# A change to a kernel

A Trainium2 kernel in raw Bass. Each change is traced through the code before it is run; then its result is given, and at the end why.

## The inputs

The reference program's inputs, by name, type and shape:

~~~text
x: float32 [16, 128, 256]
ctx_2048: float32 [16, 128, 256]
mask_BxS2_bk0: bool [16, 128]
L0_xattn_wq: float32 [256, 256]
L0_xattn_bq: float32 [256]
L0_xattn_wkv: float32 [512, 256]
L0_xattn_bkv: float32 [512]
L0_xattn_wp: float32 [256, 256]
L0_xattn_bp: float32 [256]
L0_ffn_attn_norm_w: float32 [256]
L0_ffn_q_w: float32 [2048, 256]
L0_ffn_k_w: float32 [512, 256]
L0_ffn_v_w: float32 [512, 256]
L0_ffn_o_w: float32 [256, 2048]
L0_ffn_q_norm_w: float32 [128]
L0_ffn_k_norm_w: float32 [128]
L0_ffn_ffn_norm_w: float32 [256]
L0_ffn_gate_w: float32 [8, 256]
L0_ffn_wg: float32 [8, 176, 256]
L0_ffn_wu: float32 [8, 176, 256]
L0_ffn_wd: float32 [8, 256, 176]
L1_ffn_w_gate: float32 [1024, 256]
L1_ffn_w_up: float32 [1024, 256]
L1_ffn_w_down: float32 [256, 1024]
L1_ffn_subln_weight: float32 [1024]
L2_xattn_q_w: float32 [256, 256]
L2_xattn_q_b: float32 [256]
L2_xattn_k_w: float32 [256, 256]
L2_xattn_k_b: float32 [256]
L2_xattn_v_w: float32 [256, 256]
L2_xattn_v_b: float32 [256]
L2_xattn_k_img_w: float32 [256, 256]
L2_xattn_k_img_b: float32 [256]
L2_xattn_v_img_w: float32 [256, 256]
L2_xattn_v_img_b: float32 [256]
L2_xattn_o_w: float32 [256, 256]
L2_xattn_o_b: float32 [256]
L2_xattn_norm_q_w: float32 [256]
L2_xattn_norm_k_w: float32 [256]
L2_xattn_norm_k_img_w: float32 [256]
L2_ffn_A: float32 [64, 16, 256]
L2_ffn_B: float32 [64, 256, 16]
L2_ffn_W: float32 [256, 256]
L2_ffn_bias: float32 [256]
L3_xattn_Wq: float32 [256, 256]
L3_xattn_bq: float32 [256]
L3_xattn_Wkv: float32 [256, 512]
L3_xattn_bkv: float32 [512]
L3_xattn_Wp: float32 [256, 256]
L3_xattn_bp: float32 [256]
L3_ffn_gate_w: float32 [8, 256]
L3_ffn_expert_gate: float32 [8, 176, 256]
L3_ffn_expert_up: float32 [8, 176, 256]
L3_ffn_expert_down: float32 [8, 256, 176]
L3_ffn_shared_gate: float32 [352, 256]
L3_ffn_shared_up: float32 [352, 256]
L3_ffn_shared_down: float32 [256, 352]
~~~

## The kernel

This version passes the check below. Parts that the changes do not touch are left out, as marked.

~~~python
import itertools
from contextlib import ExitStack
import concourse.bass as bass
from concourse import mybir
F32 = mybir.dt.float32
BF16 = mybir.dt.bfloat16
F16 = mybir.dt.float16
U16 = mybir.dt.uint16
U8 = mybir.dt.uint8
ALU = mybir.AluOpType
ACT = mybir.ActivationFunctionType
X = mybir.AxisListType.X
RMAX = bass.bass_isa.ReduceOp.max
RADD = bass.bass_isa.ReduceOp.add
P = 128
B = 16
D = 256
# ... lines 18 to 20 left out
E, I, ISH = 8, 176, 352
# ... lines 22 to 24 left out
PAIR = 2
# ... lines 26 to 33 left out
W_BIT = dict(wg=DC * F, wu=DC * F, wd=F // P * D, g=F)
W_XATT2 = dict(wq=DC * D, wk=DC * D, wv=DC * D, wo=DC * D, bq=D, bk=D, bv=D, bo=D, nq=D, nk=D)
W_ARROW = dict(a=DC * AR * RR, b=AR * RR // P * D, w=DC * D, bias=D)
# ... lines 37 to 42 stand in the diff
def part(arena, layout, name):
    names = list(layout)
    at = sum(layout[k] for k in names[:names.index(name)])
    return arena[:, at:at + layout[name]]
# ... lines 47 to 103 left out
def hand_on(sp, k, hand):
    for which, dram in hand["next"]:
        sp.dma_start(k["head"][:, which], pair_of(dram, 0)).then_inc(k["first_loaded"], 16)
# ... lines 107 to 113 stand in the diff
def xatt0(nc, k, x_in, x_out, ctx_T, arena, load_next, hand):
    XR, XB, CR = 4, 9, 4
    with ExitStack() as ctx:
        def sb(name, shape, dt=F32):
            return ctx.enter_context(nc.sbuf_tensor("xatt0_" + name, shape, dt))
        def w(name):
            return part(arena, W_XATT0, name)
# ... lines 121 to 126 left out
        S = k["psum"][:, 0:4, :].rearrange("p g (c m) -> p g c m", c=4)
# ... lines 128 to 134 left out
        YB = k["psum"][:, 7, 0:D]
# ... lines 136 to 182 left out
        def _(sp):
# ... lines 184 to 188 left out
            def load_x(t):
# ... lines 190 to 196 left out
                sp.dma_start(x_tile(t), x_in[t]).then_inc(s[f"x_loaded{t % XR}"], 16)
# ... lines 198 to 219 left out
        def _(pool):
# ... lines 221 to 224 left out
            def keep(t):
                x_ready(pool, t)
                if t >= XB:
                    pool.wait_ge(s["y"], t - XB + 1)
                nc.gpsimd.tensor_tensor(xr[:, t % XB], x_tile(t), w("bp"), ALU.add).then_inc(s["kept"], 1)
# ... lines 230 to 235 left out
            def scale_keys():
                pool.wait_ge(s["columns"], 1)
                wk = w("wk").rearrange("p (c d) -> p c d", c=DC)
                nc.gpsimd.tensor_tensor(wk, wk, col[:, 0].unsqueeze(1).to_broadcast([P, DC, D]), ALU.mult).then_inc(s["keys_scaled"], 1)
# ... lines 240 to 250 left out
        def _(act):
# ... lines 252 to 274 left out
            def exp(t):
                act.wait_ge(s["sT_psum"], t + 1)
                nc.scalar.activation(pT[:, :, 0:2], S[:, :, 0:2], ACT.Exp, scale=HD ** -0.5).then_inc(s["exped"], 1)
            def exp_rest(t):
                nc.scalar.activation(pT[:, :, 2:4], S[:, :, 2:4], ACT.Exp, scale=HD ** -0.5).then_inc(s["exped"], 1)
# ... lines 280 to 314 left out
        def _(dve):
# ... lines 316 to 326 left out
            nc.vector.tensor_copy(wide[:], wsm[:, :, 1:2].to_broadcast([P, 2 * DC, P])).then_inc(s["wide"], 1)
# ... lines 328 to 383 left out
            def output(t):
# ... lines 385 to 389 left out
                nc.vector.tensor_tensor(o[:].rearrange("p (h d) -> p h d", h=NH), OG[:, :, 0:HD],
                                        rd[:].unsqueeze(2).to_broadcast([P, NH, HD]), ALU.mult).then_inc(s["o_norm"], 1)
# ... lines 392 to 399 left out
            def residual(t):
# ... lines 401 to 403 left out
                nc.vector.scalar_tensor_tensor(ys[:, t % 2], YB, osm[:, t % 3, 1:2], col[:, 1], ALU.mult, ALU.mult).then_inc(s["y_scaled"], 1)
# ... lines 405 to 418 left out
        def _(pe):
# ... lines 420 to 432 left out
            def scores(t):
                pe.wait_ge(s["qT"], t + 1)
                if t >= 1:
                    pe.wait_ge(s["exped"], 2 * t)
# ... lines 437 to 460 left out
            def attend(t):
                pe.wait_ge(s["exped"], 2 * t + 2)
# ... lines 463 to 565 left out
def gqa(nc, k, x_in, hid_out, arena, load_next, hand):
# ... lines 567 to 572 left out
    with ExitStack() as ctx:
        def sb(name, shape, dt=F32):
            return ctx.enter_context(nc.sbuf_tensor("gqa_" + name, shape, dt))
# ... lines 576 to 583 left out
        S = BIG.rearrange("p b (c m) -> p b c m", c=4)
# ... lines 585 to 650 left out
        def _(pool):
            def causal_mask():
                nc.gpsimd.memset(cmask[:], 0.0).then_inc(s["mask_made"], 1)
                pool.wait_ge(s["mask_made"], 1)
                nc.gpsimd.affine_select(out=cmask[:], in_=cmask[:], compare_op=ALU.is_ge, fill=NEG, base=0,
                                        pattern=[[-1, P]], channel_multiplier=1).then_inc(s["mask_made"], 1)
# ... lines 657 to 821 left out
        def _(pe):
# ... lines 823 to 877 left out
            def attend(t):
                pe.wait_ge(s["v_copied"], t + 1)
                for b in range(4):
# ... lines 881 to 883 left out
                    else:
                        pe.wait_ge(s["shifted"], t * 4 + b + 1)
# ... lines 886 to 908 left out
def moe(nc, k, layout, x_in, src_in, out, arena, load_next, hand, ternary=None):
# ... lines 910 to 918 left out
    with ExitStack() as ctx:
        def sb(name, shape, dt=F32):
            return ctx.enter_context(nc.sbuf_tensor(("moe0_" if first else "moe3_") + name, shape, dt))
# ... lines 922 to 931 left out
        YB = k["psum"][:, 7, :]
# ... lines 933 to 939 left out
        tok = sb("tok", [P, PAIR, D])
# ... lines 941 to 965 left out
        def _(sp):
            def load_h(i):
                if i == NI - 1:
                    sp.wait_ge(k["last_stored"], hand["last"])
                if i >= 2:
                    if first:
                        sp.wait_ge(s["tok"], i - 1)
                        sp.wait_ge(s["res"], i - 1)
                    else:
                        sp.wait_ge(s["srcT_psum"], i - 1)
                sp.dma_start(h_pair(i), pair_of(src_in, i)).then_inc(s[f"h_loaded{i % 2}"], 16)
            def load_x(i):
                if i >= XR:
                    sp.wait_ge(s["y"], i - XR + 1)
                sp.dma_start(x_pair(i), pair_of(x_in, i)).then_inc(s[f"x_loaded{i % XR}"], 16)
# ... lines 981 to 988 left out
            for i in range(NI + 2):
# ... lines 990 to 995 left out
                if i == 4 and hand["next"]:
                    sp.wait_ge(s["y"], 1)
                    sp.wait_ge(s["tok"], 1)
                    sp.wait_ge(s["res"], 1)
# ... lines 1000 to 1006 left out
        def _(pool):
            nc.gpsimd.iota(index[:, 0], pattern=[[-1, E]], base=E, channel_multiplier=0, allow_small_or_imprecise_dtypes=True)
            nc.gpsimd.iota(index[:, 1], pattern=[[1, E]], base=1, channel_multiplier=0, allow_small_or_imprecise_dtypes=True).then_inc(s["tables"], 1)
            def residual_in(i):
                x_ready(pool, i)
                if first:
                    h_ready(pool, i)
                    nc.gpsimd.tensor_tensor(flat(x_pair(i)), flat(x_pair(i)), flat(h_pair(i)), ALU.add).then_inc(s["res"], 1)
# ... lines 1015 to 1017 left out
            def rstd(i):
                pool.wait_ge(s["var"], i + 1)
                nc.gpsimd.tensor_tensor(sm[:, 1], sm[:, 0], k["neg_half"][:].to_broadcast([P, PAIR]), ALU.pow).then_inc(s["rstd"], 1)
# ... lines 1021 to 1023 left out
            def combine(i, j):
                pool.wait_ge(s["weights"], i + 1)
                pool.wait_ge(s["h_part"], i * SEQ + (j + 1) * NC)
                hv = h[:, i % 2, j].rearrange("p (e i) -> p e i", i=I)
                nc.gpsimd.tensor_tensor(hv, hv, cw[:, i % 2, j].unsqueeze(2).to_broadcast([P, SETS, I]), ALU.mult).then_inc(s["h_done"], 1)
# ... lines 1029 to 1049 left out
        def _(act):
# ... lines 1051 to 1056 left out
            def exp(i):
                act.wait_ge(s["shifted"], i + 1)
                nc.scalar.activation(flat(rt[:, 1]), flat(rt[:, 0]), ACT.Exp).then_inc(s["exped"], 1)
# ... lines 1060 to 1115 left out
        def _(dve):
# ... lines 1117 to 1142 left out
            def norm(i):
# ... lines 1144 to 1151 left out
                last.then_inc(s["tok"], 1)
            def logits(i):
                L = FB[:, 0:PAIR * E].rearrange("p (j e) -> p j e", j=PAIR)
                dve.wait_ge(s["logit_psum"], i + 1)
                nc.vector.tensor_reduce(sm[:, 3], L, X, ALU.max).then_inc(s["lmax"], 1)
                dve.wait_ge(s["lmax"], i + 1)
                nc.vector.tensor_tensor(rt[:, 0], L, sm[:, 3].unsqueeze(2).to_broadcast([P, PAIR, E]), ALU.subtract).then_inc(s["shifted"], 1)
            def route(i):
# ... lines 1160 to 1162 left out
                dve.wait_ge(s["exped"], i + 1)
# ... lines 1164 to 1199 left out
                nc.vector.tensor_tensor(cw[:, i % 2, :, 0:E], rt[:, 9], wide(sm[:, 10]), ALU.mult).then_inc(s["weights"], 1)
# ... lines 1201 to 1208 left out
            def residual(i):
                dve.wait_ge(s["y_psum"], (i + 1) * PAIR)
                if first:
                    dve.wait_ge(s["res"], i + 1)
                if i >= 2:
                    dve.wait_ge(s[f"stored{i % 2}"], i // 2 * 16)
                nc.vector.tensor_tensor(flat(y[:, i % 2]), YB, flat(x_pair(i)), ALU.add).then_inc(s["y"], 1)
# ... lines 1216 to 1265 left out
        def _(pe):
# ... lines 1267 to 1269 left out
            def turn_src(i):
                h_ready(pe, i)
                if i >= 1:
                    pe.wait_ge(s["shifted"], i)
# ... lines 1274 to 1285 left out
            def turn_tok(i):
                pe.wait_ge(s["tok"], i + 1)
                if first and i >= 1:
                    pe.wait_ge(s["shifted"], i)
# ... lines 1290 to 1294 left out
            def logits(i):
# ... lines 1296 to 1299 left out
                last.then_inc(s["logit_psum"], 1)
            def gate_up(i, q):
# ... lines 1302 to 1307 left out
                for bank, wt, sem in ((GB, wg, "g_psum"), (UB, wu, "u_psum")):
# ... lines 1309 to 1332 left out
            for i in range(NI + 2):
# ... lines 1334 to 1336 left out
                for j in range(PAIR):
# ... lines 1338 to 1361 left out
                    if not first and front and j == 0:
                        turn_tok(i)
                    if back:
# ... lines 1365 to 1371 stand in the diff
    WORDS = DC * XI + 2 * D
    STRIDE = B * P
    GROUPS = [(0, 6), (6, 12), (12, B)]
    SHARED_CHUNKS = [(0, P), (P, P), (2 * P, ISH - 2 * P)]
    RR_, YR = 8, 4
    blocks_at = 11
    with ExitStack() as ctx:
        def sb(name, shape, dt=F32):
            return ctx.enter_context(nc.sbuf_tensor("moe3_" + name, shape, dt))
        def w(name):
            return part(arena, W_MOE3, name)
# ... lines 1383 to 1389 stand in the diff
            kept_stored0 kept_stored1 kept_stored2 kept_stored3
            gathered0 gathered1 gathered2 gathered3 first_added y stored0 stored1 stored2 stored3""")
        GB = k["psum"][:, 0, 0:ISH]
# ... lines 1393 to 1404 left out
        YB = k["psum"][:, 7, D:2 * D]
        before = sb("before", [P, P], BF16)
# ... lines 1407 to 1409 left out
        count = sb("count", [P, NB])
        cum = sb("cum", [P, len(GROUPS) + 1, E], BF16)
        xk = sb("xk", [P, B, D])
        ht = sb("ht", [P, 2, PAIR, D])
        srcT = sb("srcT", [P, PAIR, DC, P])
# ... lines 1415 to 1421 stand in the diff
        pick = sb("pick", [P, 2, B, E])
        sel = sb("sel", [P, B, E], BF16)
# ... lines 1424 to 1430 stand in the diff
        bs = sb("bs", [P, 4, NB])
        bi = sb("bi", [P, 2, NB], mybir.dt.int32)
# ... lines 1433 to 1445 stand in the diff
        def flat(t):
            return t.rearrange("p j d -> p (j d)")
        def pair(t, i):
            return t[:, i * PAIR:(i + 1) * PAIR]
# ... lines 1450 to 1459 left out
        def _(sp):
            def load_h(i):
# ... lines 1462 to 1464 left out
                    sp.wait_ge(s["srcT_psum"], i - 1)
                sp.dma_start(h_pair(i), pair_of(src_in, i)).then_inc(s[f"h_loaded{i % 2}"], 16)
            def load_x(r, a, b):
# ... lines 1468 to 1480 stand in the diff
            load_h(1)
            load_x(0, 2, 4)
            load_x(1, 4, 8)
            load_x(2, 8, 16)
            for i in range(2, NI):
# ... lines 1486 to 1499 stand in the diff
        @block.gpsimd
        def _(pool):
            def bias(i):
# ... lines 1503 to 1510 left out
                x = k["head"][:, 0] if i == 0 else pair(xk, i)
                nc.gpsimd.tensor_tensor(pair(xk, i), x, w("bp").unsqueeze(1).to_broadcast([P, PAIR, D]), ALU.add).then_inc(s["biased"], 1)
            def rstd(i):
                pool.wait_ge(s["var"], i + 1)
                nc.gpsimd.tensor_tensor(sm[:, 1], sm[:, 0], k["neg_half"][:].to_broadcast([P, PAIR]), ALU.pow).then_inc(s["rstd"], 1)
            def scatter(g):
# ... lines 1517 to 1534 stand in the diff
            nc.gpsimd.iota(index[:], pattern=[[-1, E]], base=E, channel_multiplier=0, allow_small_or_imprecise_dtypes=True)
            nc.gpsimd.iota(cum[:, 0], pattern=[[B, E]], base=0, channel_multiplier=0, allow_small_or_imprecise_dtypes=True)
            nc.gpsimd.iota(upto[:], pattern=[[1, E], [-1, E]], base=1, channel_multiplier=0, allow_small_or_imprecise_dtypes=True)
            nc.gpsimd.iota(count[:], pattern=[[1, NB]], base=0, channel_multiplier=0, allow_small_or_imprecise_dtypes=True).then_inc(s["tables"], 1)
# ... lines 1539 to 1543 left out
                    bias(i + 1)
                for g in group_after(i - 3):
                    scatter(g)
# ... lines 1547 to 1556 stand in the diff
                act.wait_ge(s["srcT_psum"], i + 1)
                if i >= 1:
                    act.wait_ge(s["p_psum"], i)
                nc.scalar.copy(srcT[:].rearrange("p j c m -> p (j c m)"), SRC).then_inc(s["srcT"], 1)
# ... lines 1561 to 1566 stand in the diff
                nc.scalar.activation(rt[:, 1, a:b], rt[:, 0, a:b], ACT.Exp).then_inc(s["exped"], 1)
            def shared_silu(t):
                act.wait_ge(s["g_psum"], t + 1)
# ... lines 1570 to 1579 left out
            def copy_rows(n):
                act.wait_ge(s["rows_turned"], n + 1)
# ... lines 1582 to 1593 left out
                nc.scalar.copy(bhT[:, n % 2].rearrange("p c m -> p (c m)"), HT).then_inc(s["hidden_copied"], 1)
            for i in range(NI + 1):
                if i < NI:
# ... lines 1597 to 1602 stand in the diff
                        exp(g)
                    if i == NI:
                        shared_silu(i - 1)
# ... lines 1606 to 1609 left out
            for n in range(NB + 2):
                if n < NB:
                    copy_rows(n)
                if 1 <= n <= NB:
# ... lines 1614 to 1620 left out
        def _(dve):
            steps = itertools.count(1)
            def chained(instruction):
                instruction.then_inc(s["route"], 1)
                dve.wait_ge(s["route"], next(steps))
# ... lines 1626 to 1640 left out
            def norm(i):
# ... lines 1642 to 1644 left out
                last.then_inc(s["tok"], 1)
            def keep_logits(i):
                dve.wait_ge(s["logit_psum"], i + 1)
                nc.vector.tensor_copy(pair(rt[:, 5], i), LOGITS).then_inc(s["logit_kept"], 1)
            def shift(g):
                a, b = GROUPS[g]
                dve.wait_ge(s["logit_kept"], b // PAIR)
                nc.vector.tensor_reduce(rs[:, 0, a:b], rt[:, 5, a:b], X, ALU.max).then_inc(s["lmax"], 1)
                dve.wait_ge(s["lmax"], g + 1)
                nc.vector.tensor_tensor(rt[:, 0, a:b], rt[:, 5, a:b], wide(rs[:, 0, a:b], b - a), ALU.subtract).then_inc(s["shifted"], 1)
            def choose(g):
# ... lines 1656 to 1659 left out
                dve.wait_ge(s["exped"], g + 1)
# ... lines 1661 to 1663 left out
                for c in range(2):
                    left = prob if c == 0 else rest
                    chained(nc.vector.tensor_reduce(rs[:, 3 + c, a:b], left, X, ALU.max))
                    chained(nc.vector.tensor_tensor(tied, left, wide(rs[:, 3 + c, a:b], m), ALU.is_equal))
                    chained(nc.vector.tensor_tensor(tied, tied, spots, ALU.mult))
                    chained(nc.vector.tensor_reduce(rs[:, 5, a:b], tied, X, ALU.max))
                    chained(nc.vector.tensor_tensor(pick[:, c, a:b], tied, wide(rs[:, 5, a:b], m), ALU.is_equal))
                    if c == 0:
                        chained(nc.vector.scalar_tensor_tensor(rest, pick[:, 0, a:b], -2.0, prob, ALU.mult, ALU.add))
                nc.vector.tensor_tensor(sel[:, a:b], pick[:, 0, a:b], pick[:, 1, a:b], ALU.add).then_inc(s["chosen"], 1)
                dve.wait_ge(s["chosen"], g + 1)
                chained(nc.vector.tensor_reduce(rs[:, 5, 0:E], sel[:, a:b].rearrange("p t e -> p e t"), X, ALU.add))
# ... lines 1676 to 1682 stand in the diff
                for c in range(2):
                    nc.vector.tensor_tensor(at_e[:, c, a:b], PLACE[:, a:b], pick[:, c, a:b], ALU.mult).then_inc(s["place"], 1)
                dve.wait_ge(s["place"], 3 * g + 2)
                nc.vector.tensor_reduce(at_f[:, :, a:b], at_e[:, :, a:b], X, ALU.add).then_inc(s["place"], 1)
                dve.wait_ge(s["place"], 3 * g + 3)
                nc.vector.tensor_copy(at_i[:, :, a:b], at_f[:, :, a:b]).then_inc(s["placed"], 1)
            def blocks():
                total, near, blocks_e, lead, ends = (be[:, m] for m in range(5))
                eb = [P, NB, E]
                dve.wait_ge(s["rank_psum"], len(GROUPS))
                chained(nc.vector.tensor_scalar(near, TOTAL, 1.0 / P, 0.49609375, ALU.mult, ALU.add))
# ... lines 1694 to 1705 left out
                nc.vector.tensor_copy(bi[:], bs[:, 2:4]).then_inc(s["block_table"], 1)
# ... lines 1707 to 1711 left out
            def residual(t):
                dve.wait_ge(s["shared_y"], t + 1)
                dve.wait_ge(s["tok"], t // PAIR + 1)
                nc.vector.tensor_tensor(xk[:, t], YS, xk[:, t], ALU.add).then_inc(s["residual"], 1)
# ... lines 1716 to 1718 left out
                    dve.wait_ge(s["hidden_turned"], n - 1)
                nc.vector.tensor_tensor(bh[:, n % 2], bsg[:, n % 2], GU[n % 2][:, I:XI], ALU.mult).then_inc(s["block_h"], 1)
            def block_keep(n):
# ... lines 1722 to 1740 stand in the diff
                    shared_product(i - 1)
                stats(i)
                if i >= 2:
                    residual(i - 2)
                    for g in group_after(i - 2):
                        place(g)
# ... lines 1747 to 1785 left out
        def _(pe):
# ... lines 1787 to 1808 left out
            def turn_tok(i):
                pe.wait_ge(s["tok"], i + 1)
                if i >= 1:
                    pe.wait_ge(s["logit_kept"], i)
# ... lines 1813 to 1817 left out
            def logits(i):
# ... lines 1819 to 1823 left out
                last.then_inc(s["logit_psum"], 1)
            def rank(g):
                a, b = GROUPS[g]
                pe.wait_ge(s["chosen"], g + 1)
                if g >= 1:
                    pe.wait_ge(s["place"], 3 * g - 1)
                if g >= 1:
                    pe.wait_ge(s["counted"], g)
# ... lines 1832 to 1840 left out
                last.then_inc(s["rank_psum"], 1)
# ... lines 1842 to 1856 left out
            def shared_down(t):
# ... lines 1858 to 1860 left out
                if t == blocks_at:
                    pe.wait_ge(s["block_kept"], NB)
# ... lines 1863 to 1865 left out
            def turn_rows(n):
                pe.wait_ge(s[f"rows_loaded{n % RR_}"], (n // RR_ + 1) * 16)
# ... lines 1868 to 1871 left out
                last.then_inc(s["rows_turned"], 1)
# ... lines 1873 to 1886 left out
            def block_down(n, at):
                pe.wait_ge(s["hidden_copied"], n + 1)
                if n >= 1:
                    pe.wait_ge(s["block_kept"], n)
# ... lines 1891 to 1924 left out
            pe.wait_ge(s["block_table"], 1)
            place = {}
# ... lines 1927 to 1943 left out
def xatt2(nc, k, x_in, x_out, ctx_T, arena, load_next, hand):
    XR, XB, CR = 4, 10, 5
    with ExitStack() as ctx:
        def sb(name, shape, dt=F32):
            return ctx.enter_context(nc.sbuf_tensor("xatt2_" + name, shape, dt))
# ... lines 1949 to 1954 left out
        S = k["psum"][:, 0:4, :].rearrange("p g (c m) -> p g c m", c=4)
# ... lines 1956 to 1960 left out
        YB = k["psum"][:, 7, 0:D]
# ... lines 1962 to 1998 left out
        def _(sp):
# ... lines 2000 to 2004 left out
            def load_x(t):
# ... lines 2006 to 2012 left out
                sp.dma_start(x_tile(t), x_in[t]).then_inc(s[f"x_loaded{t % XR}"], 16)
# ... lines 2014 to 2040 left out
        def _(pool):
# ... lines 2042 to 2044 left out
            def keep(t):
                pool.wait_ge(s["normed"], t + 1)
                x_ready(pool, t)
                if t >= XB:
                    pool.wait_ge(s["y"], t - XB + 1)
                nc.gpsimd.tensor_tensor(xr[:, t % XB], x_tile(t), w("bo"), ALU.add).then_inc(s["kept"], 1)
# ... lines 2051 to 2055 left out
            def rms(t):
                pool.wait_ge(s["ms_eps"], t + 1)
                nc.gpsimd.tensor_tensor(sm[:, t % 2, 6:8], sm[:, t % 2, 4:6], k["neg_half"][:].to_broadcast([P, 2]), ALU.pow).then_inc(s["rms"], 1)
# ... lines 2059 to 2066 left out
        def _(act):
# ... lines 2068 to 2090 left out
            def exp(t):
                act.wait_ge(s["sT_psum"], t + 1)
                for h in range(2):
                    c = slice(2 * h, 2 * h + 2)
                    nc.scalar.activation(pT[:, :, c], S[:, :, c], ACT.Exp, scale=HD ** -0.5).then_inc(s["exped"], 1)
# ... lines 2096 to 2110 left out
        def _(dve):
# ... lines 2112 to 2159 left out
            def output(t):
# ... lines 2161 to 2165 left out
                nc.vector.tensor_tensor(o[:].rearrange("p (h d) -> p h d", h=NH), OG[:, :, 0:HD],
                                        rd[:].unsqueeze(2).to_broadcast([P, NH, HD]), ALU.mult).then_inc(s["o_norm"], 1)
            def residual(t):
# ... lines 2169 to 2172 left out
                nc.vector.tensor_tensor(y[:, t % 2], YB, xr[:, t % XB], ALU.add).then_inc(s["y"], 1)
# ... lines 2174 to 2184 left out
        def _(pe):
# ... lines 2186 to 2188 left out
            def scores(t):
                pe.wait_ge(s["qT"], t + 1)
                if t >= 1:
                    pe.wait_ge(s["exped"], 2 * t)
# ... lines 2193 to 2215 left out
            def attend(t):
                pe.wait_ge(s["exped"], 2 * t + 2)
# ... lines 2218 to 2317 left out
def arrow(nc, k, x_in, x_out, arena, load_next, hand):
# ... lines 2319 to 2321 left out
    with ExitStack() as ctx:
        def sb(name, shape, dt=F32):
            return ctx.enter_context(nc.sbuf_tensor("arrow_" + name, shape, dt))
# ... lines 2325 to 2332 left out
        YB = k["psum"][:, 6, 0:D]
# ... lines 2334 to 2395 left out
        def _(pool):
# ... lines 2397 to 2401 left out
            def keep(t):
                x_ready(pool, t)
                if t >= XB:
                    pool.wait_ge(s["y"], t - XB + 1)
                nc.gpsimd.tensor_tensor(xb[:, t % XB], x_tile(t), w("bias"), ALU.add).then_inc(s["biased"], 1)
# ... lines 2407 to 2446 left out
        def _(dve):
# ... lines 2448 to 2465 left out
            def route(t):
# ... lines 2467 to 2486 left out
                nc.vector.tensor_scalar(nr[:, j, 5], sel, 1.0 / TOP, None, ALU.mult).then_inc(s["route"], 1)
# ... lines 2488 to 2509 left out
        def _(pe):
            a, wt = (w(m).rearrange("p (c o) -> p c o", c=DC) for m in ("a", "w"))
# ... lines 2512 to 2551 left out
def qkv3(nc, k, x_in, ctx_T, qT_out, steps, KT, V, v_step, arena, load_next, hand, qT, qt):
    W3 = 3 * 32
    XR, CR = 4, 4
    with ExitStack() as ctx:
        def sb(name, shape, dt=F32):
            return ctx.enter_context(nc.sbuf_tensor("qkv3_" + name, shape, dt))
# ... lines 2558 to 2832 left out
def attend3(nc, k, qT_in, steps, out, KT, V, v_step, arena, load_next, hand, qt):
# ... lines 2834 to 2842 left out
    with ExitStack() as ctx:
        def sb(name, shape, dt=F32):
            return ctx.enter_context(nc.sbuf_tensor("attend3_" + name, shape, dt))
# ... lines 2846 to 2849 left out
        S = k["psum"][:, 0:4, :].rearrange("p (u b) c -> p u (b c)", b=2)
# ... lines 2851 to 2949 left out
        def _(dve):
# ... lines 2951 to 2959 left out
            def row_steps(t):
                j = t % 2
                dve.wait_ge(s["exped"], (t + 1) * UN)
# ... lines 2963 to 2965 left out
            def scale_rows(t):
# ... lines 2967 to 2971 left out
                nc.vector.tensor_tensor(o[:, j].rearrange("p (h d) -> p h d", d=HD), O.rearrange("p (h d) -> p h d", d=HD),
                                        tot[:, j, 1].unsqueeze(2).to_broadcast([P, NH, HD]), ALU.mult).then_inc(s["scaled"], 1)
# ... lines 2974 to 2990 left out
        def _(pe):
# ... lines 2992 to 3004 left out
            def turn(u):
                rank = turned_ahead[u]
                pe.wait_ge(s["exped"], u + 1)
# ... lines 3008 to 3041 left out
def mask_bit(nc, k, x_in, x_out, ctx_T, ctx_rows, masks, arena, load_next, hand, ternary):
# ... lines 3043 to 3047 left out
    with ExitStack() as ctx:
        def sb(name, shape, dt=F32):
            return ctx.enter_context(nc.sbuf_tensor("mbit_" + name, shape, dt))
# ... lines 3051 to 3063 left out
        YB = k["psum"][:, 7, :].rearrange("p (j d) -> p j d", j=PAIR)
# ... lines 3065 to 3103 left out
        def _(sp):
            def load(i):
                if i >= XR:
                    sp.wait_ge(s["x2"], i - XR + 1)
                pair = slice(i * PAIR, (i + 1) * PAIR)
                if i == NI - 1:
                    sp.wait_ge(k["last_stored"], hand["last"])
                if i >= 1:
                    sp.dma_start(xt[:, i % XR], pair_of(x_in, i)).then_inc(s[f"x_loaded{i % XR}"], 16)
                sp.dma_start(ct[:, i % XR], ctx_T[pair].rearrange("t p c m -> p t c m")).then_inc(s[f"t_loaded{i % XR}"], 16)
                sp.dma_start(cr[:, i % XR], ctx_rows[pair].rearrange("t p d -> p t d")).then_inc(s[f"c_loaded{i % XR}"], 16)
# ... lines 3115 to 3134 left out
        def _(pool):
            nc.gpsimd.memset(ones[:], 1.0).then_inc(s["constants"], 1)
            def x_rstd(i):
                pool.wait_ge(s["x_var"], i + 1)
                nc.gpsimd.tensor_tensor(xs[:, i % 2, 1], xs[:, i % 2, 0], k["neg_half"][:].to_broadcast([P, PAIR]), ALU.pow).then_inc(s["x_rstd"], 1)
            def rstd(i):
                pool.wait_ge(s["var"], i + 1)
                nc.gpsimd.tensor_tensor(bs[:, i % 3, 1], bs[:, i % 3, 0], k["neg_half"][:].to_broadcast([P, PAIR]), ALU.pow).then_inc(s["rstd"], 1)
            def rstd2(i):
                pool.wait_ge(s["var2"], i + 1)
                nc.gpsimd.tensor_tensor(bs[:, i % 3, 12], bs[:, i % 3, 11], k["neg_half"][:].to_broadcast([P, PAIR]), ALU.pow).then_inc(s["rstd2"], 1)
# ... lines 3146 to 3159 left out
        def _(act):
# ... lines 3161 to 3169 left out
            def exp(i):
                act.wait_ge(s["bias"], i + 1)
                for j in range(PAIR):
                    nc.scalar.activation(pr[:, j], SM[:, 0, j], ACT.Exp, bias=xs[:, i % 2, 3, j:j + 1], scale=D ** -0.5,
                                         accum_out=xs[:, i % 2, 4, j:j + 1]).then_inc(s["exped"], 1)
# ... lines 3175 to 3216 left out
        def _(dve):
# ... lines 3218 to 3240 left out
            def readout(i):
                r = xs[:, i % 2]
                dve.wait_ge(s["exped"], (i + 1) * PAIR)
# ... lines 3244 to 3347 left out
        def _(pe):
# ... lines 3349 to 3413 left out
            def turn_p(i):
                pe.wait_ge(s["exped"], (i + 1) * PAIR)
# ... lines 3416 to 3446 left out
                at(turn_b, i)
                at(turn_x, i + 1)
def build(nc, x, ctx_T, out, packs):
# ... lines 3450 to 3456 stand in the diff
        loaded = ctx.enter_context(nc.semaphore("first_weights"))
        size = [max(words(v) for v in (W_XATT0, W_MOE0, W_XATT2, W_QKV3)),
                max(words(v) for v in (W_GQA, W_BIT, W_ARROW, W_MOE3))]
        arena = [ctx.enter_context(nc.sbuf_tensor(f"arena{i}", [P, size[i]], F32)) for i in range(2)]
        psum = ctx.enter_context(nc.psum_tensor("psum", [P, 8, 512], F32))
        ident = ctx.enter_context(nc.sbuf_tensor("ident", [P, P], F32))
        ident_b = ctx.enter_context(nc.sbuf_tensor("ident_b", [P, P], BF16))
        neg_half = ctx.enter_context(nc.sbuf_tensor("neg_half", [P, 1], F32))
        scratch = ctx.enter_context(nc.sbuf_tensor("scratch", [P, 32], F32))
        head = ctx.enter_context(nc.sbuf_tensor("head", [P, 2, PAIR, D], F32))
# ... lines 3467 to 3473 stand in the diff
                 rows_cleared=rows_cleared, held=[])
        def loader(name, layout, a):
            def start(sp, sem):
                sp.dma_start(arena[a][:, 0:words(layout)], packs[name]).then_inc(sem, 16)
# ... lines 3478 to 3481 left out
        with nc.Block() as block:
            @block.sync
            def _(sp):
                for step in loader("xatt0", W_XATT0, 0):
                    step(sp, loaded)
                hand_on(sp, k, dict(next=[(0, x["x"])]))
# ... lines 3488 to 3494 stand in the diff
                for m in (ident, ident_b):
                    nc.gpsimd.affine_select(out=m[:], in_=m[:], compare_op=ALU.not_equal, fill=1.0, base=0,
                                            pattern=[[-1, P]], channel_multiplier=1).then_inc(ready, 1)
        def hand(n, first, last, *following):
            return dict(side=n % 2, first=first * 16, last=last * 16, next=following)
        x0, x1 = (0, res[0]), (0, res[1])
        xatt0(nc, k, x["x"], res[0], ctx_T, arena[0], loader("gqa", W_GQA, 1), hand(0, 1, 0, x0))
        gqa(nc, k, res[0], hid, arena[1], loader("moe0", W_MOE0, 0), hand(1, 2, 2, x0, (1, hid)))
        with ExitStack() as kept:
            ternary = dict(ws=kept.enter_context(nc.sbuf_tensor("ternary_steps", [P, 5, 3], F32)),
                           wb=kept.enter_context(nc.sbuf_tensor("ternary_weights", [P, 3, DC * F], BF16)),
                           minus_magic=kept.enter_context(nc.sbuf_tensor("minus_magic", [P, 1], F32)),
                           w=[part(arena[1], W_BIT, n) for n in ("wg", "wu", "wd")])
            moe(nc, k, W_MOE0, res[0], hid, res[1], arena[0], loader("bit", W_BIT, 1), hand(2, 4, 4, x1), ternary)
            mask_bit(nc, k, res[1], res[0], ctx_T, x["ctx"], x["mask"], arena[1], loader("xatt2", W_XATT2, 0), hand(3, 5, 5, x0), ternary)
        xatt2(nc, k, res[0], res[1], ctx_T, arena[0], loader("arrow", W_ARROW, 1), hand(4, 6, 6, x1))
        arrow(nc, k, res[1], res[0], arena[1], loader("qkv3", W_QKV3, 0), hand(5, 7, 8, x0))
        with ExitStack() as kept:
            KT = kept.enter_context(nc.sbuf_tensor("keys_turned", [96, B, NH // 2, P], BF16))
            V = kept.enter_context(nc.sbuf_tensor("values", [P, B, D], F16))
            v_step = kept.enter_context(nc.sbuf_tensor("values_step", [P, D], F32))
            steps = kept.enter_context(nc.sbuf_tensor("queries_step", [P, B, NH], F32))
            q_rows = kept.enter_context(nc.sbuf_tensor("queries_rows", [96, 2, NH * P // 2], F32))
# ... lines 3518 to 3524 stand in the diff
    import numpy as np
    import concourse.bacc as bacc
# ... lines 3527 to 3591 left out
    ctx = g("ctx_2048")
# ... lines 3593 to 3607 left out
~~~

## The check

Each version is built for the chip and then run in the instruction-level simulator with its race detector on. The run must end, and the outputs must be finite and agree with the reference within bounds. A version can fail by a data race, a semaphore race, a deadlock, NaN or inf, wrong values, a read of memory that it has not written, or a refusal by the build. The simulator fills memory that was never written with NaN and refuses most reads of bytes that still belong to an earlier tile.

## Change 1, to the kernel above

~~~diff
--- before.py
+++ after.py
@@ -37,6 +37,8 @@
 W_QKV3 = dict(wq=DC * D, wk=DC * D, wv=DC * D, bq=D, bk=D, bv=D)
 XW = DC * 2 * I + 2 * D
 ROWS_SPREAD = (E * B + E) * P
+RW = D + 2
+TAKEN = 2 * B * P
 W_MOE3 = dict(wp=DC * D, bp=D, gate=DC * E, sgu=DC * 2 * ISH, sd=3 * D, ex=E * XW)
 def words(layout):
     return sum(layout.values())
@@ -107,7 +109,7 @@
 def clear_rows(sp, k, i):
     n = ROWS_SPREAD // (B + 1)
     rows = k["spread"][i * n:(i + 1) * n].rearrange("(r p) d -> p r d", p=P)
-    sp.dma_start(rows, k["zeros"][:].unsqueeze(1).to_broadcast([P, n // P, D])).then_inc(k["rows_cleared"], 16)
+    sp.dma_start(rows, k["zeros"][:].unsqueeze(1).to_broadcast([P, n // P, RW])).then_inc(k["rows_cleared"], 16)
 def keep_busy(nc, k, bank, n):
     for _ in range(n):
         nc.tensor.matmul(k["psum"][:, bank, :], k["ident_b"][:], k["ident_b"][:].unsqueeze(1).to_broadcast([P, 4, P]), start=True, stop=True)
@@ -1365,7 +1367,7 @@
                         down(i - 2, j)
                     if mid and not first and j == 1:
                         gate_up(i - 1, j * NC + 3)
-def mixture3(nc, k, x_in, src_in, out, spread, arena, hand):
+def mixture3(nc, k, x_in, src_in, out, spread, taken, arena, spare, hand):
     NB = B * P * 2 // P + E - 1
     XI = 2 * I
     CH = I // 2
@@ -1383,7 +1385,7 @@
         s = semaphores(nc, k, "moe3_", """
             tables bounds x_loaded0 x_loaded1 x_loaded2 h_loaded0 h_loaded1
             biased srcT_psum srcT p_psum summed stats mean var rstd tok tokT_psum tokT
-            logit_psum logit_kept lmax shifted exped route chosen counted rank_psum place placed block_table
+            logit_psum logit_kept weights lmax shifted exped route chosen counted rank_psum place placed copied block_table
             scattered g_psum silu shared_h turned_shared shared_hT shared_y residual
             rows_loaded0 rows_loaded1 rows_loaded2 rows_loaded3 rows_loaded4 rows_loaded5 rows_loaded6 rows_loaded7 rows_turned rows_copied
             block_gu block_silu block_h hidden_turned hidden_copied block_y block_kept
@@ -1415,7 +1417,8 @@
         st = sb("st", [P, PAIR, 6])
         mv = sb("mv", [P, PAIR, 2])
         sm = sb("sm", [P, 2, PAIR])
-        tok = sb("tok", [P, B, D])
+        rowed = sb("rowed", [P, B, 2, RW])
+        tok = rowed[:, :, 0, 0:D]
         tokT = sb("tokT", [P, B, DC, P])
         rt = sb("rt", [P, 6, B, E])
         rs = sb("rs", [P, 8, B])
@@ -1424,7 +1427,7 @@
         at_e = sb("at_e", [P, 2, B, E])
         at_f = sb("at_f", [P, 2, B])
         at_i = sb("at_i", [P, 2, B], mybir.dt.int32)
-        wt = sb("wt", [P, 2, B])
+        wt = rowed[:, :, :, D + 1].rearrange("p t c -> p c t")
         be = sb("be", [P, 6, E])
         bm = sb("bm", [P, E, E])
         bc = sb("bc", [P, NB, E])
@@ -1433,13 +1436,13 @@
         sg = sb("sg", [P, ISH])
         hs = sb("hs", [P, ISH])
         hsT = sb("hsT", [P, 3, P])
-        rows = sb("rows", [P, RR_, D])
+        rows = sb("rows", [P, RR_, RW])
         rowsT = sb("rowsT", [P, 2, DC, P])
         bsg = sb("bsg", [P, 2, I])
         bh = sb("bh", [P, 2, I])
         bhT = sb("bhT", [CH, 2, 2, P])
         yk = sb("yk", [P, YR, D])
-        yg = sb("yg", [P, 4, 2, D])
+        yg = spare[:, 0:8 * D].rearrange("p (t c d) -> p t c d", t=4, c=2)
         acc = sb("acc", [P, 2, D])
         y = k["y"][:, hand["side"]].rearrange("p (t d) -> p t d", d=D)
         block = ctx.enter_context(nc.Block())
@@ -1468,13 +1471,14 @@
                 sp.dma_start(xk[:, a:b], x_in[a:b].rearrange("t p d -> p t d")).then_inc(s[f"x_loaded{r}"], 16)
             def load_rows(n):
                 if n >= RR_:
-                    sp.wait_ge(s["rows_turned"], n - RR_ + 1)
+                    sp.wait_ge(s[f"kept_stored{n % YR}"], (n - RR_) // YR * 16 + 16)
                 at = sp.value_load(bi[0:1, 1, n:n + 1], min_val=0, max_val=ROWS_SPREAD - P)
                 sp.dma_start(rows[:, n % RR_], spread[bass.ds(at, P)]).then_inc(s[f"rows_loaded{n % RR_}"], 16)
-                return at
-            def keep(n, at):
-                sp.wait_ge(s["block_kept"], n + 1)
-                sp.dma_start(spread[bass.ds(at, P)], yk[:, n % YR]).then_inc(s[f"kept_stored{n % YR}"], 16)
+            def collect(t):
+                if t >= 4:
+                    sp.wait_ge(s["y"], t - 3)
+                both = taken[0:TAKEN].rearrange("(c t p) d -> t p c d", c=2, p=P)
+                sp.dma_start(yg[:, t % 4], both[t]).then_inc(s[f"gathered{t % 4}"], 16)
             def store(t):
                 sp.wait_ge(s["y"], t + 1)
                 sp.dma_start(out[t], y[:, t % 4]).then_inc(s[f"stored{t % 4}"], 16)
@@ -1486,14 +1490,15 @@
                 load_h(i)
             sp.wait_ge(s["block_table"], 1)
             sp.wait_ge(s["scattered"], 2 * B * 16)
-            place = {}
-            for n in range(RR_):
-                place[n] = load_rows(n)
             for n in range(NB):
-                if n + RR_ < NB:
-                    place[n + RR_] = load_rows(n + RR_)
-                keep(n, place[n])
+                load_rows(n)
+            for r in range(YR):
+                sp.wait_ge(s[f"kept_stored{r}"], (NB - r + YR - 1) // YR * 16)
+            for t in range(4):
+                collect(t)
             for t in range(B):
+                if t + 4 < B:
+                    collect(t + 4)
                 store(t)
             for r in range(4):
                 sp.wait_ge(s[f"stored{r}"], B // 4 * 16)
@@ -1517,18 +1522,18 @@
                 if g == 0:
                     pool.wait_ge(k["rows_cleared"], (B + 1) * 16)
                 pool.wait_ge(s["placed"], g + 1)
+                pool.wait_ge(s["weights"], g + 1)
                 for t in range(*GROUPS[g]):
-                    pool.wait_ge(s["tok"], t // PAIR + 1)
+                    pool.wait_ge(s["copied"], t // PAIR + 1)
                     for c in range(2):
                         nc.gpsimd.indirect_dma_start(out=spread[:, :], out_offset=bass.IndirectOffsetOnAxis(ap=at_i[:, c, t:t + 1], axis=0),
-                                                     in_=tok[:, t], in_offset=None).then_inc(s["scattered"], 16)
-            def gather(t):
-                if t >= 4:
-                    pool.wait_ge(s["y"], t - 3)
-                for c in range(2):
-                    nc.gpsimd.indirect_dma_start(out=yg[:, t % 4, c], out_offset=None, in_=spread[:, :],
-                                                 in_offset=bass.IndirectOffsetOnAxis(ap=at_i[:, c, t:t + 1], axis=0)).then_inc(s[f"gathered{t % 4}"], 16)
+                                                     in_=rowed[:, t, c], in_offset=None).then_inc(s["scattered"], 16)
+            def send_back(n):
+                pool.wait_ge(s["block_kept"], n + 1)
+                nc.gpsimd.indirect_dma_start(out=taken[:, :], out_offset=bass.IndirectOffsetOnAxis(ap=rows[:, n % RR_, D:D + 1].bitcast(mybir.dt.int32), axis=0),
+                                             in_=yk[:, n % YR], in_offset=None, bounds_check=TAKEN - 1, oob_is_err=False).then_inc(s[f"kept_stored{n % YR}"], 16)
             bias(0)
+            nc.gpsimd.iota(rowed[:, :, :, D].bitcast(mybir.dt.int32), pattern=[[P, B], [B * P, 2]], base=0, channel_multiplier=1)
             nc.gpsimd.memset(every[:], 1.0).then_inc(s["bounds"], 1)
             pool.wait_ge(s["bounds"], 1)
             nc.gpsimd.affine_select(out=before[:], in_=every[:], compare_op=ALU.is_gt, fill=0.0, base=0, pattern=[[1, P]], channel_multiplier=-1)
@@ -1547,10 +1552,8 @@
             for i in range(NI - 3, NI):
                 for g in group_after(i):
                     scatter(g)
-            for r in range(4):
-                pool.wait_ge(s[f"kept_stored{r}"], (NB - r + YR - 1) // YR * 16)
-            for t in range(B):
-                gather(t)
+            for n in range(NB):
+                send_back(n)
         @block.scalar
         def _(act):
             def turned_src(i):
@@ -1561,6 +1564,9 @@
             def turned_tok(i):
                 act.wait_ge(s["tokT_psum"], i + 1)
                 nc.scalar.copy(pair(tokT, i).rearrange("p j c m -> p (j c m)"), TOK).then_inc(s["tokT"], 1)
+            def second_rows(i):
+                act.wait_ge(s["tok"], i + 1)
+                nc.scalar.copy(pair(rowed, i)[:, :, 1, 0:D], pair(rowed, i)[:, :, 0, 0:D]).then_inc(s["copied"], 1)
             def exp(g):
                 a, b = GROUPS[g]
                 act.wait_ge(s["shifted"], g + 1)
@@ -1597,6 +1603,7 @@
                     turned_src(i)
                 if i >= 1:
                     turned_tok(i - 1)
+                    second_rows(i - 1)
                     if i < NI:
                         shared_silu(i - 1)
                     for g in group_after(i - 1):
@@ -1676,7 +1683,7 @@
                 nc.vector.tensor_tensor(cum[:, g + 1], cum[:, g], rs[:, 5, 0:E], ALU.add).then_inc(s["counted"], 1)
                 chained(nc.vector.scalar_tensor_tensor(rs[:, 6, a:b], rs[:, 3, a:b], 1e-20, rs[:, 4, a:b], ALU.add, ALU.add))
                 chained(nc.vector.reciprocal(rs[:, 7, a:b], rs[:, 6, a:b]))
-                chained(nc.vector.tensor_tensor(wt[:, :, a:b], rs[:, 3:5, a:b], rs[:, 7, a:b].unsqueeze(1).to_broadcast([P, 2, m]), ALU.mult))
+                nc.vector.tensor_tensor(wt[:, :, a:b], rs[:, 3:5, a:b], rs[:, 7, a:b].unsqueeze(1).to_broadcast([P, 2, m]), ALU.mult).then_inc(s["weights"], 1)
             def place(g):
                 a, b = GROUPS[g]
                 dve.wait_ge(s["rank_psum"], g + 1)
@@ -1722,19 +1729,19 @@
                 dve.wait_ge(s["block_y"], n + 1)
                 if n >= YR:
                     dve.wait_ge(s[f"kept_stored{n % YR}"], n // YR * 16)
-                nc.vector.tensor_copy(yk[:, n % YR], YB).then_inc(s["block_kept"], 1)
+                nc.vector.tensor_scalar(yk[:, n % YR], YB, rows[:, n % RR_, D + 1:RW], None, ALU.mult).then_inc(s["block_kept"], 1)
             def combine(ts):
                 for t in ts:
-                    dve.wait_ge(s[f"gathered{t % 4}"], (t // 4 + 1) * 32)
+                    dve.wait_ge(s[f"gathered{t % 4}"], (t // 4 + 1) * 16)
                     dve.wait_ge(s["residual"], t + 1)
                     if t >= 2:
                         dve.wait_ge(s["y"], t - 1)
-                    nc.vector.scalar_tensor_tensor(acc[:, t % 2], yg[:, t % 4, 0], wt[:, 0, t:t + 1], xk[:, t], ALU.mult, ALU.add).then_inc(s["first_added"], 1)
+                    nc.vector.tensor_tensor(acc[:, t % 2], yg[:, t % 4, 0], xk[:, t], ALU.add).then_inc(s["first_added"], 1)
                 for t in ts:
                     dve.wait_ge(s["first_added"], t + 1)
                     if t >= 4:
                         dve.wait_ge(s[f"stored{t % 4}"], t // 4 * 16)
-                    nc.vector.scalar_tensor_tensor(y[:, t % 4], yg[:, t % 4, 1], wt[:, 1, t:t + 1], acc[:, t % 2], ALU.mult, ALU.add).then_inc(s["y"], 1)
+                    nc.vector.tensor_tensor(y[:, t % 4], yg[:, t % 4, 1], acc[:, t % 2], ALU.add).then_inc(s["y"], 1)
             dve.wait_ge(s["tables"], 1)
             for i in range(NI):
                 if i >= 1:
@@ -3450,7 +3457,8 @@
     res = [nc.dram_tensor(f"residual{i}", [B, P, D], F32, kind="Internal").ap() for i in range(2)]
     hid = nc.dram_tensor("hidden", [B, P, D], F32, kind="Internal").ap()
     att = nc.dram_tensor("attended", [B, P, D], F32, kind="Internal").ap()
-    spread = nc.dram_tensor("spread_rows", [ROWS_SPREAD, D], F32, kind="Internal").ap()
+    spread = nc.dram_tensor("spread_rows", [ROWS_SPREAD, RW], F32, kind="Internal").ap()
+    taken = nc.dram_tensor("expert_rows", [TAKEN, D], F32, kind="Internal").ap()
     qT = nc.dram_tensor("queries_turned", [B, 96, NH * P], BF16, kind="Internal").ap()
     with ExitStack() as ctx:
         ready = ctx.enter_context(nc.semaphore("constants_ready"))
@@ -3467,7 +3475,7 @@
         ys = ctx.enter_context(nc.sbuf_tensor("stored_rows", [P, 2, 2 * PAIR * D], F32))
         first_loaded = ctx.enter_context(nc.semaphore("first_loaded"))
         last_stored = ctx.enter_context(nc.semaphore("last_stored"))
-        zeros = ctx.enter_context(nc.sbuf_tensor("zeros", [P, D], F32))
+        zeros = ctx.enter_context(nc.sbuf_tensor("zeros", [P, RW], F32))
         rows_cleared = ctx.enter_context(nc.semaphore("rows_cleared"))
         k = dict(scratch=scratch, ready=ready, psum=psum, ident=ident, ident_b=ident_b, neg_half=neg_half,
                  head=head, y=ys, first_loaded=first_loaded, last_stored=last_stored, zeros=zeros, spread=spread,
@@ -3488,7 +3496,9 @@
             @block.gpsimd
             def _(pool):
                 nc.gpsimd.memset(neg_half[:], -0.5)
-                nc.gpsimd.memset(zeros[:], 0.0)
+                nc.gpsimd.memset(zeros[:, 0:D], 0.0)
+                nc.gpsimd.iota(zeros[:, D:D + 1].bitcast(mybir.dt.int32), pattern=[[0, 1]], base=TAKEN, channel_multiplier=0)
+                nc.gpsimd.memset(zeros[:, D + 1:RW], 0.0)
                 nc.gpsimd.memset(ident[:], 0.0)
                 nc.gpsimd.memset(ident_b[:], 0.0).then_inc(ready, 1)
                 pool.wait_ge(ready, 1)
@@ -3518,7 +3528,7 @@
             q_ahead = kept.enter_context(nc.sbuf_tensor("queries_ahead", [96, 2, NH * P], BF16))
             qkv3(nc, k, res[0], ctx_T, qT, steps, KT, V, v_step, arena[0], nothing, hand(6, 8, 10), q_rows, q_ahead)
             attend3(nc, k, qT, steps, att, KT, V, v_step, arena[0], loader("moe3", W_MOE3, 1), hand(7, 10, 12, x0, (1, att)), q_ahead)
-        mixture3(nc, k, res[0], att, out, spread, arena[1], hand(8, 12, 14))
+        mixture3(nc, k, res[0], att, out, spread, taken, arena[1], arena[0], hand(8, 12, 14))
         end_program(nc, k)
 _NAMES = ["xatt0", "gqa", "moe0", "bit", "xatt2", "arrow", "qkv3", "moe3"]
 def kernel(**inputs):
~~~

### Trace

1. Hunks in order.
- Constants: RW = 258, TAKEN = 2·16·128 = 4096.
- `clear_rows`: source widened to RW columns.
- `mixture3` signature: gains `taken` and `spare`.
- Semaphores: adds `weights` and `copied`.
- SBUF: `rowed` [P,16,2,258] replaces `tok` and `wt`, which become views; `rows` gets RW columns; `yg` moves into `spare`.
- SP: `load_rows` waits on `kept_stored`; `keep` goes; `collect` arrives.
- Pool: `scatter` sends `rowed[:, t, c]`; `gather` goes; `send_back` and an iota arrive.
- ACT: `second_rows`.
- DVE: the `wt` product increments `weights`; `block_keep` multiplies by a row weight; `combine` uses plain adds.
- `build`: wider `spread`, new DRAM `taken`, `zeros` holding 4096 in column D, `arena[0]` passed as `spare`.

2. Clearing. ROWS_SPREAD = (128+8)·128 = 17408, so n = 1024 and the source is [P,8,258], matching `(r p) d`. Seventeen calls cover all rows, as `rows_cleared` at `(B + 1) * 16` expects. Are all 258 columns of `zeros` written? Columns 0:256 and 257 by memset, 256 by the int32 iota with `base=TAKEN`. These precede the Pool memset of `ident_b` that increments `ready`, followed by a wait. The line that starts the clears is left out, but its source is still prepared ahead of that increment. Every unused spread row therefore carries zero data, index 4096 and weight 0.

3. Who writes each field of `rowed` before the scatter? Columns 0:D of copy 0 come from `norm` through the view `tok`, with `tok` incremented. Copy 1 comes from `second_rows`, which waits `tok` at i+1 and increments `copied`; ACT runs it at i = 1..8 for pairs 0..7. Column D is the Pool iota: value 128·t + 2048·c + p. Column D+1 is the DVE product, incrementing `weights`.
The scatter waits `placed`, `weights` at g+1, and `copied` at t//2+1: for t = 0, 1; for t = 15, 8. The iota has no increment of its own; it stands before `memset(every[:], 1.0).then_inc(s["bounds"], 1)` and `pool.wait_ge(s["bounds"], 1)`. The Trainium skill warns that Pool program order does not order the eight cores against each other, but an instruction's completion takes all eight, and each core does the iota before its share of the memset. The `bounds` wait thus covers the iota too. All 258 columns are written.

4. The `wt` product lost its `chained` wait. Does a later DVE write overtake its inputs? It reads `rs` rows 3, 4 and 7 at columns a:b. Later groups write those rows at other columns; `rs[:, 5, 0:E]` is row 5. The `steps` counter is drawn only inside `chained`, so no count is skipped. The output is read only by scatters behind `weights`. Closed.

5. Legality of views and operands. `rowed[:, :, :, D]` is [P,16,2], agreeing with the iota's two pattern levels; the bitcast keeps 4-byte size. `wt` is [P,2,16], and `wt[:, :, a:b]` fits the product's [P,2,m]. `tok` is now strided by 516 words per tile. Most of its users in `norm` and `turn_tok` are left out, so no flattening of it can be checked. The new `tensor_scalar` has one PSUM input and a [P,1] fp32 pointer in SBUF, writing SBUF: legal. The new adds have two SBUF inputs, both starting at partition 0, so the quadrant hang does not apply.

6. Row ring. NB = 32+7 = 39. For n = 8 the load waits `kept_stored0` ≥ 16: `send_back(0)`. For n = 20 it waits `kept_stored0` ≥ 64: (20−8)//4 = 3, so 48+16; sends 0,4,8,12 are four increments, the last being block 12, the old occupant of slot 4. For n = 38 it waits `kept_stored2` ≥ 128: blocks 2..30, eight sends, and 30 occupied slot 6. Correct.
That send waited `block_kept`, which came after `block_y`, after the PE work, after `rows_turned`. Dropping the direct `rows_turned` wait leaves no reader of the slot behind. `block_keep` reads column D+1 with no direct `rows_loaded` wait, but `block_y` follows PE's wait on it. The index column is read by the DMA whose completion is awaited.

7. Can two sends share one semaphore in flight? `send_back(n+4)` needs `block_kept` at n+5, and `block_keep(n+4)` waits `kept_stored{n % 4}` for block n. The increments are serial per semaphore. `yk` is protected by the same wait. SP, PE, ACT, DVE and Pool form no cycle: load n needs only block n−8 finished, and the first eight loads need nothing from `kept_stored`.

8. Are sends to `taken` distinct and complete? Indices 128t+2048c+p cover 0..4095 once each. The Trainium skill demands unique indices within one indirect scatter: real rows are unique, while padding rows repeat 4096. `bounds_check=TAKEN - 1, oob_is_err=False` marks these to be dropped, so the repeats do not reach memory. Blocks used by no expert hold cleared rows and write nothing. Whether every routed row falls in some block depends on `blocks`, mostly left out; its table and placement arithmetic are not altered.

9. Collecting. SP waits `kept_stored0` ≥ 160 ((39+3)//4 = 10 sends: 0..36), and `kept_stored3` ≥ 144 (nine sends: 3..35). All 39 writes have landed before any read of `taken`. `both[t]` is [P,2,256], laid out `(c t p)`, matching the index formula. `collect(4)` waits `y` ≥ 1 and `collect(15)` waits `y` ≥ 12, releasing slot 3 last used by tile 11. `combine` waits `gathered` at 16, 32, 48, 64: one DMA per tile instead of two, so 16 per turn is right. SP issues `collect(t + 4)` then `store(t)`, both on `y` ≥ t+1, so no new cycle appears.

10. `yg` in `arena[0]`: 8·256 = 2048 words. `W_XATT2` alone takes 4·512+6·256 = 3584 words if DC = 2, so the slice fits. Could an earlier stage still use it? The load under way beforehand is `loader("moe3", W_MOE3, 1)`, to the other arena, and `qkv3` loads `nothing`. The collects follow the whole block chain through PE, ACT, DVE and Pool, all past the previous stage in their own streams. Closed.

11. Arithmetic: weight·y is formed per row, then `xk` plus both copies is summed: the same value as before. Padding gives 0·0, finite.

12. Space. `rowed` is 33024 against 16384+128; `rows` +64; `zeros` +8; `yg` −8192: net 8392 bytes per partition. Visible tensors of this stage with its globals and `arena[1]` (50752) come to about 172 KB of the about 208 KiB that the Trainium skill leaves. `W_MOE0`, which likely sizes `arena[0]`, is left out, so the total cannot be formed. About 40 KB remains for it, and this is an open risk of a refusal.

13. Weighing. No printed wait or count fails. The riskiest new access is the collect's read of `taken`, closed by `sp.wait_ge(s[f"kept_stored{r}"], (NB - r + YR - 1) // YR * 16)`. What remains is the unformed SBUF total and unseen uses of the strided `tok`. The forecast is a pass, with a build refusal the main alternative.

Verdict before the run: it passes the check (chance of passing: 69 in 100).

### Result

The version passed the check. It also gave the right result on a Trainium2 chip.

## Why change 1 passed

A near version failed with a data race:

~~~text
RaceCondition: Single-core race (core 0)
WRITE(expert_rows) without proper synchronization with prior op WRITE(expert_rows) that updates moe3_kept_stored0 to 160, but this WRITE only waited on moe3_kept_stored0 >= 144 since its last clear or decrement (16 increments before that are not counted). Both are SDMA packets (numbered per (queue, engine) ring, over the whole run, in the order their producers registered them): prior is packet #68 on SWDGE queue 0 (qPoolDynamic) engine 8; current is packet #69 on SWDGE queue 0 (qPoolDynamic) engine 8: same ring (engine 8), but no packet from #68 up to (not including) #69 carries DMB or WB, and [cut]
[cut]
~~~

From that version to this one:

~~~diff
--- before.py
+++ after.py
@@ -1532,5 +1532,5 @@
                 pool.wait_ge(s["block_kept"], n + 1)
                 nc.gpsimd.indirect_dma_start(out=taken[:, :], out_offset=bass.IndirectOffsetOnAxis(ap=rows[:, n % RR_, D:D + 1].bitcast(mybir.dt.int32), axis=0),
-                                             in_=yk[:, n % YR], in_offset=None).then_inc(s[f"kept_stored{n % YR}"], 16)
+                                             in_=yk[:, n % YR], in_offset=None, bounds_check=TAKEN - 1, oob_is_err=False).then_inc(s[f"kept_stored{n % YR}"], 16)
             bias(0)
             nc.gpsimd.iota(rowed[:, :, :, D].bitcast(mybir.dt.int32), pattern=[[P, B], [B * P, 2]], base=0, channel_multiplier=1)
@@ -3459,5 +3459,5 @@
     att = nc.dram_tensor("attended", [B, P, D], F32, kind="Internal").ap()
     spread = nc.dram_tensor("spread_rows", [ROWS_SPREAD, RW], F32, kind="Internal").ap()
-    taken = nc.dram_tensor("expert_rows", [TAKEN + P, D], F32, kind="Internal").ap()
+    taken = nc.dram_tensor("expert_rows", [TAKEN, D], F32, kind="Internal").ap()
     qT = nc.dram_tensor("queries_turned", [B, 96, NH * P], BF16, kind="Internal").ap()
     with ExitStack() as ctx:
@@ -3498,5 +3498,5 @@
                 nc.gpsimd.memset(neg_half[:], -0.5)
                 nc.gpsimd.memset(zeros[:, 0:D], 0.0)
-                nc.gpsimd.iota(zeros[:, D:D + 1].bitcast(mybir.dt.int32), pattern=[[0, 1]], base=TAKEN, channel_multiplier=1)
+                nc.gpsimd.iota(zeros[:, D:D + 1].bitcast(mybir.dt.int32), pattern=[[0, 1]], base=TAKEN, channel_multiplier=0)
                 nc.gpsimd.memset(zeros[:, D + 1:RW], 0.0)
                 nc.gpsimd.memset(ident[:], 0.0)
~~~

The easiest place to break was the padding rows that `send_back` writes. Every unused row of `spread` carries the index that `clear_rows` copied from `zeros`, and two sends may be in flight together: `send_back(n)` waits only `block_kept` at n+1, and `block_keep` waits only for the send four blocks earlier.

In the passing version the padding index is always TAKEN = 4096. `bounds_check=TAKEN - 1, oob_is_err=False` drops it, so only routed rows, with their own indices 0 to 4095, reach `taken`.

The near version gave padding the indices 4096 + p and 128 extra rows in `taken`. These are distinct inside one DMA but the same from block to block. The prior write raises `moe3_kept_stored0` to 160, the tenth send, block 36. The current one waited only for 144. It is likely block 37, whose `block_kept` wait carries DVE's 36 // 4 · 16 = 144. The message names `expert_rows`, not the rows; the differing lines point to padding.

The deciding rule is in the message and the DMA page: the same ring does not order two writes; a completion wait does. `collect` reads only `taken[0:TAKEN]`, so the near version's harm on a chip is not shown.

The trace in hindsight. The forecast was right. Step 8 decided it: routed indices fall on 0 to 4095 once each, and the 4096 padding is dropped. It cited uniqueness within one DMA; the near version shows that order between sends mattered as well.

Recounted: 39 blocks, waits of 160 and 144, 8392 bytes of growth, and about 172 KB visible all hold, the last with `arena[1]` taken at the size of `W_MOE3`; the code sizes it by the largest of four packs, and some of their sizes are left out.

Step 8's reading of the bounds check was an assumption, and blocks not overlapping rests on the left-out part of `blocks`. Steps 2, 5, 6, 10 and 12 also rest on left-out lines: the start of the clears, uses of `tok`, the PE chain, the earlier stage's use of `arena[0]`, and `W_MOE0`. The pass settles the space doubt for the build; the correct chip result supports the rest.

To carry over. When an indirect scatter sends padding rows to a dump area, check that two sends in flight never write the same dump row, since distinct indices within one DMA do not order separate DMAs; an index dropped by the bounds check avoids the write altogether.
